# A change to a kernel

A Trainium2 kernel in raw Bass for eight cores. Each change is traced through the code before it is run; then its result is given, and at the end why.

## The inputs

From the reference program:

~~~python
kernel_name = 'mk_prb_d1_jaxref_2048_4ddb0f'
~~~

The reference program's inputs, by name, type and shape, before any split over the cores:

~~~text
L0_attn_x: float32 [4, 4096, 2048]
L0_attn_Wq: float32 [2048, 2048]
L0_attn_Wk: float32 [2048, 2048]
L0_attn_Wv: float32 [2048, 2048]
L0_attn_Wgk1: float32 [2048, 16]
L0_attn_Wgk2: float32 [16, 2048]
L0_attn_bgk2: float32 [2048]
L0_attn_Wg: float32 [2048, 2048]
L0_attn_gnorm_w: float32 [128]
L0_attn_Wo: float32 [2048, 2048]
L0_ffn_Wr: float32 [2048, 8]
L0_ffn_Wg: float32 [8, 2048, 1408]
L0_ffn_Wu: float32 [8, 2048, 1408]
L0_ffn_Wd: float32 [8, 1408, 2048]
L0_ffn_Sg: float32 [2048, 5632]
L0_ffn_Su: float32 [2048, 5632]
L0_ffn_Sd: float32 [5632, 2048]
L0_ffn_Wsg: float32 [2048, 1]
~~~

## The kernel

This version passes the check below. Parts that the changes do not touch are left out, as marked.

~~~python
import numpy as np
from contextlib import ExitStack
import ml_dtypes
import concourse.bass as bass
import concourse.mybir as mybir
from concourse.bass_utils import run_bass_kernel_spmd
F32 = mybir.dt.float32
BF16 = mybir.dt.bfloat16
I32 = mybir.dt.int32
AF = mybir.ActivationFunctionType
ALU = mybir.AluOpType
T = 2048
D = 2048
H = 16
DH = 128
NCH = T // 128
KB = D // 128
NT = T // 128
F = 1408
FB = F // 128
FS = 5632
NE = 8
NSH = FS // 128
TS = 256
NX = 23
SLOTS = NX * TS
NBLK = H + NSH
SKIP = float(1 << 20)
EPS = 1e-5
LNSCALE = float(np.log(np.float32(128.0) ** np.float32(-0.5)))
SQ128 = float(np.sqrt(np.float32(128.0)))
CZ, CEPS, CE128, CONE, CLN = 0, 1, 2, 3, 4
NU = NSH
NQ = 4 * NU
CONV_P, CONV_S = 1, 2
LN_Q, RT_Q, Z1_Q = 8, 20, 4
NPJ = 5
NV0 = 12
class Own:
    def __init__(self, eng, sem):
        self.eng, self.sem, self.n, self.last = eng, sem, {}, None
    def settle(self):
        if self.last:
            self.eng.wait_ge(*self.last)
    def done(self, inst, sem=None):
        sem = sem or self.sem
        self.n[sem.name] = self.n.get(sem.name, 0) + 1
        self.last = (sem, self.n[sem.name])
        return inst.then_inc(sem, 1)
class Groups:
    def __init__(self, kinds, by_v, by_s):
        self.at = {g: i for i, g in enumerate(kinds)}
        self.kinds = kinds
        self.v, self.s = [], []
        nv = ns = 0
        for (k, _h, _q) in kinds:
            nv += k in by_v
            ns += k in by_s
            self.v.append(nv)
            self.s.append(ns)
def pre_head(h):
    if h < H - 4:
        order = [("k", 0), ("z", 0), ("k", 1), ("z", 1), ("k", 2), ("z", 2), ("k", 3), ("z", 3)]
    else:
        order = [("k", 0), ("z", 0), ("k", 1), ("z", 1), ("z", 2), ("z", 3), ("k", 2), ("k", 3)]
    return [(kind, h + (kind == "z"), q) for kind, q in order if h + (kind == "z") < H]
def late_sums(h):
    return H - 4 < h < H
def pre_groups():
    out = [("z", 0, q) for q in range(4)] + [("v", -1, tb) for tb in range(NV0, NT)]
    for h in range(H):
        out += pre_head(h)
        if h < H - 4:
            out += [("v", h, j) for j in range(4)]
    return out
def seg_groups():
    out = [("z", 0, q) for q in range(4)] + [(k, 0, q) for k in "kv" for q in range(4)]
    for h in range(H):
        for q in range(4):
            if h + 1 < H:
                out.append(("z", h + 1, q))
            out.append(("q", h, q))
        for k in ("g", "k", "v") if h + 1 < H else ("g",):
            out += [(k, h + (k != "g"), q) for q in range(4)]
    return out
def build_nc():
    nc = bass.Bass("TRN2", target_bir_lowering=False)
    es = ExitStack()
    def din(name, shape, dt=F32):
        return nc.dram_tensor(name, list(shape), dt, kind="ExternalInput").ap()
    def sem(name):
        return es.enter_context(nc.semaphore(name))
# ... lines 93 to 105 left out
    wsg_h = din("wsg", (D, 1))
    egu_h = din("egu", (NE * FB * 128 * 2, KB * 128))
    ewd_h = din("ewd", (NE * F, D))
    sgu_h = din("sgu", (NSH, 128, 2 * KB * 128))
    wfin_h = din("wfin", (4, 128, NBLK * 512))
    y_out = nc.dram_tensor("y", [T, D], F32, kind="ExternalOutput").ap()
    def scratch(name, shape, dt):
        return nc.dram_tensor(name, list(shape), dt, kind="Internal").ap()
    act_hbm = scratch("act_scr", (NT, 128, NBLK, 128), BF16)
    xn_hbm = scratch("xn_scr", (T, D), BF16)
    xg_hbm = scratch("xg_scr", (SLOTS, D), BF16)
    ed_hbm = scratch("ed_scr", (NE * F, D), BF16)
    yo_hbm = [scratch(f"yo_scr{i}", (SLOTS, 512), F32) for i in range(4)]
    eye_f_c = nc.inline_tensor(np.eye(16, dtype=np.float32), "eye_f").ap()
    eye_b_c = nc.inline_tensor(np.eye(128, dtype=ml_dtypes.bfloat16), "eye_b").ap()
    triu_c = nc.inline_tensor(np.triu(np.ones((128, 128), np.float32)), "triu").ap()
    zeros_c = nc.inline_tensor(np.zeros((128, 512), np.float32), "zeros512").ap()
    rk0 = np.zeros((128, NT * 9), np.float32)
    for e in range(8):
        rk0[:, e::9] = e
    rank0_c = nc.inline_tensor(rk0, "rank0").ap()
    tri_c = nc.inline_tensor(np.triu(np.ones((128, 128)), 1).astype(ml_dtypes.bfloat16), "tri_c").ap()
    xio = np.arange(NX, dtype=np.float32)[None, :].repeat(128, 0)
    xiota_c = nc.inline_tensor(np.ascontiguousarray(xio), "xiota_c").ap()
    row = np.arange(128, dtype=np.float32)[:, None] + 128.0 * np.arange(FB, dtype=np.float32)[None, :]
    rowb_c = nc.inline_tensor(np.ascontiguousarray(row), "rowb_c").ap()
    const_ld, gnorm_ld, rt_ld, rk_ld = sem("const_ld"), sem("gnorm_ld"), sem("rt_ld"), sem("rk_ld")
    v_own, s_own = sem("v_own"), sem("s_own")
    cols_rdy, wsg_tr, wr9_rdy = sem("cols_rdy"), sem("wsg_tr"), sem("wr9_rdy")
    LN = [dict(x_ld=[sem(f"x_ld{b}{k}") for b in range(4 if k == "p" else 2)], mv=sem(f"ln_mv{k}"), rs=sem(f"ln_rs{k}"),
# ... lines 136 to 140 left out
    XP = dict(w_ld=[sem(f"xp_wld{i}") for i in range(3)], v_ld=[sem("xp_vld0"), sem("xp_vld1")],
              full=sem("xp_full"), pv=sem("xp_pv"), ps=sem("xp_ps"), ln=sem("xp_ln"),
              col=sem("xp_col"), e=sem("xp_e"), kt=sem("xp_kt"), kn=sem("xp_kn"), s_full=sem("xp_sfull"),
              s_in=sem("xp_sin"))
    SG = dict(w_ld=[sem(f"sg_wld{i}") for i in range(3)], full=sem("sg_full"), pv=sem("sg_pv"), ps=sem("sg_ps"),
              ln=sem("sg_ln"), col=sem("sg_col"), e=sem("sg_e"), tp_full=sem("sg_tpf"), tp_free=sem("sg_tpv"),
              su_full=sem("sg_suf"), su_free=sem("sg_suv"), state=sem("sg_state"))
    og_rs, rt_done = sem("og_rs"), sem("rt_done")
    og_st = [sem("og_st0"), sem("og_st1")]
    rt_sub, rt_exp = sem("rt_sub"), sem("rt_exp")
    ffg_full, ffu_full, ffs_done, ffh_done = sem("ffg_full"), sem("ffu_full"), sem("ffs_done"), sem("ffh_done")
    ff_ld = [sem(f"ff_ld{i}") for i in range(2)]
    ffh_st = [sem("ffh_st0"), sem("ffh_st1")]
    xn_st, zf_st, conv = sem("xn_st"), sem("zf_st"), sem("conv")
    sel_rdy, cnt_full, sc_ld, sc_st = sem("sel_rdy"), sem("cnt_full"), [sem("sc_ld0"), sem("sc_ld1")], sem("sc_st")
    xg_ld, xtr_full, xtr_free = [sem("xg_ld0"), sem("xg_ld1")], sem("xtr_full"), sem("xtr_free")
    egu_ld = [sem(f"egu_ld{i}") for i in range(FB)]
    ed_ld = sem("ed_ld")
    eg_full, eu_full, es_done, eh_done = sem("eg_full"), sem("eu_full"), sem("es_done"), sem("eh_done")
    ed_full, eo_done, yo_st = sem("ed_full"), sem("eo_done"), [sem("yo_st0"), sem("yo_st1")]
    wf_ld = [[sem(f"wf_ld{i}_{c}") for c in range(6)] for i in range(2)]
    act_ld, xr_ld = [sem(f"act_ld{i}") for i in range(3)], [sem(f"xr_ld{i}") for i in range(3)]
    yg_ld = [sem(f"yg_ld{i}") for i in range(3)]
    fa_full, fb_full, fa_add, fb_add, f_y = sem("fa_full"), sem("fb_full"), sem("fa_add"), sem("fb_add"), sem("f_y")
    y_st = [sem(f"y_st{i}") for i in range(3)]
    def sbl(name, shape, dt):
        return es.enter_context(nc.sbuf_tensor(name, list(shape), dt, side="left"))
# ... lines 168 to 172 left out
    idx_w = sbl("idx_w", (128, NX * FB), I32)
    idx_gu = [sbl(f"idx_gu{i}", (128, NX * FB), I32) for i in range(2)]
    gate2 = sbl("gate2", (128, NT * 2), F32)
    sgate_n = sbl("sgate_n", (128, NT), F32)
    xnT_es = ExitStack()
    def sbx(name, shape, dt):
        return xnT_es.enter_context(nc.sbuf_tensor(name, list(shape), dt, side="left"))
# ... lines 180 to 189 left out
    def on(stack):
        return lambda name, shape, dt: stack.enter_context(nc.sbuf_tensor(name, list(shape), dt, side="right"))
    rs0, rsI, rsX, rsP, rsFF, rs1, rsLN, rsAT, rsW, rsB = (ExitStack() for _ in range(10))
    sb = on(rs0)
    xt = [sb("xt0", (128, D), F32), sb("xt1", (128, D), F32)]
    sb = on(rsI)
# ... lines 196 to 198 left out
    sb = on(rsX)
# ... lines 200 to 203 left out
    sb = on(rsP)
# ... lines 205 to 215 left out
    sb = on(rsFF)
# ... lines 217 to 219 left out
    sb = on(rsLN)
# ... lines 221 to 244 left out
    sb = on(rs1)
# ... lines 246 to 260 left out
    sb = on(rsAT)
# ... lines 262 to 264 left out
    SbfAll = sb("SbfAll", (128, NCH * 128), BF16)
    oscp = [sb(f"oscp{i}", (128, 1024), BF16) for i in range(2)]
    ogh = [sb(f"ogh{i}", (128, 1024), BF16) for i in range(2)]
    rsAT.close()
    rs1.close()
    xnT_es.close()
    rsFF.close()
    rs0.close()
    sb = on(rsW)
    eguw = [sb(f"eguw{i}", (128, 2 * KB * 128), BF16) for i in range(FB)]
    edw = sb("edw", (128, FB * D), BF16)
    xgl = [sb(f"xgl{i}", (128, 2 * D), BF16) for i in range(2)]
    xgT = [sb(f"xgT{i}", (128, KB * TS), BF16) for i in range(2)]
    hx = [sb(f"hx{i}", (128, FB * TS), BF16) for i in range(2)]
    sgx = [sb(f"sgx{i}", (128, TS), F32) for i in range(2)]
    yo = [sb(f"yo{i}", (128, D), F32) for i in range(2)]
    rsW.close()
    sb = on(rsB)
    wfin = [sb("wfin0", (128, NBLK * 512), BF16)]
    actl = [sb("actl0", (128, NBLK * 128), BF16)]
    wfin.append(sb("wfin1", (128, NBLK * 512), BF16))
    actl += [sb(f"actl{i}", (128, NBLK * 128), BF16) for i in (1, 2)]
    xr = [sb(f"xr{i}", (128, 512), F32) for i in range(3)]
    yg = [sb(f"yg{i}", (128, 2 * 512), F32) for i in range(3)]
    fo = [sb(f"fo{i}", (128, 512), F32) for i in range(3)]
    ps_ff = [es.enter_context(nc.psum_tensor(f"ps_ff{i}", [128, 512], F32)) for i in range(2)]
    with ExitStack() as p:
        ps_hi = [p.enter_context(nc.psum_tensor(f"ps_hi{i}", [128, 1024], BF16)) for i in range(2)]
        ps_z1 = [p.enter_context(nc.psum_tensor("ps_z1p", [16, 2048], F32))]
    with ExitStack() as p:
        ps_hs = [p.enter_context(nc.psum_tensor(f"ps_hs{i}", [128, 1024], BF16)) for i in range(2)]
        ps_lo = [p.enter_context(nc.psum_tensor(f"ps_lo{i}", [128, 1024], BF16)) for i in range(2)]
        ps_lg = p.enter_context(nc.psum_tensor("ps_lg", [128, 512], F32))
        ps_cnt = p.enter_context(nc.psum_tensor("ps_cnt", [128, 512], F32))
    with ExitStack() as p:
        ps_z1.append(p.enter_context(nc.psum_tensor("ps_z1s", [16, 2048], F32)))
    with ExitStack() as p:
        ps_pj = ps_ff + [p.enter_context(nc.psum_tensor(f"ps_pj{i}", [128, 512], F32)) for i in range(NPJ - 2)]
        ps_kt = [p.enter_context(nc.psum_tensor(f"ps_kt{i}", [128, 1024], BF16)) for i in range(2)]
        ps_S = p.enter_context(nc.psum_tensor("ps_S", [128, 512], F32))
    with ExitStack() as p:
        pj = [p.enter_context(nc.psum_tensor(f"ps_p{i}s", [128, 512], F32)) for i in range(2)]
        su = [p.enter_context(nc.psum_tensor(f"ps_su{i}s", [128, 512], F32)) for i in range(2)]
        tp = [p.enter_context(nc.psum_tensor(f"ps_tp{i}", [128, 1024], BF16)) for i in range(2)]
    with ExitStack() as p:
        ps_xt = [p.enter_context(nc.psum_tensor(f"ps_xt{i}", [128, 1024], BF16)) for i in range(2)]
        ps_xg = [p.enter_context(nc.psum_tensor(f"ps_xg{i}", [128, 512], F32)) for i in range(2)]
        ps_xu = [p.enter_context(nc.psum_tensor(f"ps_xu{i}", [128, 512], F32)) for i in range(2)]
    ps_xd = ps_ff
    with ExitStack() as p:
        ps_fa = [p.enter_context(nc.psum_tensor(f"ps_fa{i}", [128, 512], F32)) for i in range(3)]
        ps_fb = [p.enter_context(nc.psum_tensor(f"ps_fb{i}", [128, 512], F32)) for i in range(3)]
    GR = [Groups(pre_groups(), "zk", "v"), Groups(seg_groups(), "zkq", "gv")]
    def su_at(h, r):
        return 12 * h + r
    def tp_at(h, r):
        return 6 * h + r
    W_ORDER = [("k", 0), ("v", 0)] + [(kind, h + (kind in "kv")) for h in range(H) for kind in "qgkv"
                                      if h + (kind in "kv") < H]
    W_AT = {w: i for i, w in enumerate(W_ORDER)}
    W_H = {"q": wq_h, "k": wk_h, "v": wv_h, "g": wgate_h}
    FQ = [(n % 2, n // 2) if n < LN_Q else (n // 4, n % 4) for n in range(NQ)]
    UFIRST = {u: n for n, (u, q) in enumerate(FQ) if q == 0}
    ULAST = {u: n for n, (u, q) in enumerate(FQ) if q == 3}
    NHQ = [(NQ - RT_Q - Z1_Q) // H + (h < (NQ - RT_Q - Z1_Q) % H) for h in range(H)]
    HEADQ = [RT_Q + Z1_Q + sum(NHQ[:h]) for h in range(H + 1)]
    PHASE_END = {
# ... lines 332 to 338 left out
    def phase_wait(eng, n):
        for full, value in PHASE_END[n]:
            eng.wait_ge(full, value)
    def pe_hi(t, k, i):
        L, ps = LN[k], (ps_hi, ps_hs)[k]
# ... lines 344 to 355 left out
    def pe_lo(t, i):
        L = LN[1]
        t.wait_ge(L["lo"], i + 1)
        for half in range(2):
            if i:
                t.wait_ge(L["lcp"], 2 * (i - 1) + half + 1)
            for j in range(8):
                kb = half * 8 + j
                last = t.transpose(ps_lo[half][:, j * 128:(j + 1) * 128], xlo[i % 2][:, kb * 128:(kb + 1) * 128],
                                   eye_bs[:, :])
            last.then_inc(L["ltr"], 1)
    def pe_logits(t, i):
        L = LN[1]
        t.wait_ge(L["cps"], 2 * (i + 1))
        o = ps_lg[:, i * 18:(i + 1) * 18]
        for kb in range(KB):
            hi = xnT[:, kb * T + i * 128: kb * T + (i + 1) * 128]
            t.matmul(o, hi, wr18[:, kb * 18:(kb + 1) * 18], start=(kb == 0), stop=False)
        t.wait_ge(L["lcp"], 2 * (i + 1))
        for kb in range(KB):
            last = t.matmul(o[:, 0:9], loT[i % 2][:, kb * 128:(kb + 1) * 128], wr18[:, kb * 18:kb * 18 + 9],
                            start=False, stop=(kb == KB - 1))
        last.then_inc(L["lg"], 1)
    def pe_z1(t, k, n):
        for kb in range(KB):
            last = t.matmul(ps_z1[k][0:16, n * 512:(n + 1) * 512], wgk1_b[:, kb * 16:(kb + 1) * 16],
                            xnT[:, kb * T + n * 512: kb * T + (n + 1) * 512],
                            start=(kb == 0), stop=(kb == KB - 1))
        return last
    def pe_xpj(t, g):
        if g >= NPJ:
            if GR[0].kinds[g - NPJ][0] == "v":
                t.wait_ge(XP["ps"], GR[0].s[g - NPJ])
            else:
                t.wait_ge(XP["pv"], GR[0].v[g - NPJ])
        return ps_pj[g % NPJ][:, :]
    def pe_xz(t, h, q):
        o = pe_xpj(t, GR[0].at[("z", h, q)])
        t.matmul(o, wgk2_b[0:17, h * DH:(h + 1) * DH], z1b[0:17, q * 512:(q + 1) * 512],
                 start=True, stop=True).then_inc(XP["full"], 1)
    def pe_xk(t, h, q):
        o = pe_xpj(t, GR[0].at[("k", h, q)])
        for kb in range(KB):
            off = kb * T + q * 512
            last = t.matmul(o, wkr[h % 3][:, kb * 128:(kb + 1) * 128], xnT[:, off:off + 512],
                            start=(kb == 0), stop=(kb == KB - 1))
        last.then_inc(XP["full"], 1)
    def pe_v0(t, tb):
        if tb == 0:
            t.wait_ge(XP["v_ld"][0], 16)
        elif tb >= 2:
            t.wait_ge(v0_rdy, tb - 1)
        t.wait_ge(LN[0]["cpv"], tb + 1)
        t.wait_ge(LN[0]["cps"], tb + 1)
        for kb in range(KB):
            off = kb * T + tb * 128
            last = t.matmul(ps_ff[tb % 2][:, :], xnT[:, off:off + 128], wv4[0][:, kb * 512:(kb + 1) * 512],
                            start=(kb == 0), stop=(kb == KB - 1))
        last.then_inc(v0_full, 1)
    def pe_xv(t, key, hg, tb):
        o = pe_xpj(t, GR[0].at[key])
        for kb in range(KB):
            off = kb * T + tb * 128
            last = t.matmul(o, xnT[:, off:off + 128], wv4[hg % 2][:, kb * 512:(kb + 1) * 512],
                            start=(kb == 0), stop=(kb == KB - 1))
        last.then_inc(XP["full"], 1)
    def pe_xt_k(t, h, half):
        if h:
            t.wait_ge(XP["kn"], 2 * (h - 1) + half + 1)
        t.wait_ge(XP["pv"], GR[0].v[GR[0].at[("k", h, 2 * half + 1)]])
        for j in range(8):
            c = half * 8 + j
            last = t.transpose(ps_kt[half][:, j * 128:(j + 1) * 128], kwp[:, c * 128:(c + 1) * 128], eye_bs[:, :])
        last.then_inc(XP["kt"], 1)
    def pe_xs(t, h, half):
        if half == 0 and h:
            t.wait_ge(XP["s_in"], h)
        t.wait_ge(XP["kn"], 2 * h + half + 1)
        for j in range(8):
            c = half * 8 + j
            off = c * 512 + (h % 4) * 128
            last = t.matmul(ps_S[:, 0:128], kwn[:, c * 128:(c + 1) * 128], vnat4[(h // 4) % 2][:, off:off + 128],
                            start=(c == 0), stop=(c == NCH - 1))
        if half:
            last.then_inc(XP["s_full"], 1)
# ... lines 441 to 465 left out
    def pe_spj(t, key):
        g = GR[1].at[key]
        if g >= 2:
            if GR[1].kinds[g - 2][0] in "gv":
                t.wait_ge(SG["ps"], GR[1].s[g - 2])
            else:
                t.wait_ge(SG["pv"], GR[1].v[g - 2])
        return pj[g % 2][:, :]
    def pe_z(t, h, q):
        if h >= H:
            return
        o = pe_spj(t, ("z", h, q))
        t.matmul(o, wgk2_b[0:17, h * DH:(h + 1) * DH], z1b[0:17, q * 512:(q + 1) * 512],
                 start=True, stop=True).then_inc(SG["full"], 1)
    def pe_proj(t, kind, h, q):
        if h >= H:
            return
        w = W_AT[(kind, h)]
        t.wait_ge(SG["w_ld"][w % 3], 16 * (w // 3 + 1))
        o = pe_spj(t, (kind, h, q))
        for kb in range(KB):
            off = kb * T + q * 512
            last = t.matmul(o, wring[w % 3][:, kb * 128:(kb + 1) * 128], xnT[:, off:off + 512],
                            start=(kb == 0), stop=(kb == KB - 1))
        last.then_inc(SG["full"], 1)
    def pe_tp(t, n, src, off):
        if n >= 2:
            t.wait_ge(SG["tp_free"], n - 1)
        for j in range(8):
            last = t.transpose(tp[n % 2][:, j * 128:(j + 1) * 128], src[:, off + j * 128:off + (j + 1) * 128],
                               eye_bs[:, :])
        last.then_inc(SG["tp_full"], 1)
    def pe_vT(t, h, i):
        t.wait_ge(SG["ps"], GR[1].s[GR[1].at[("v", h, 2 * i + 1)]])
        pe_tp(t, tp_at(h, i), vT, 1024 * i)
    def pe_kT(t, h, i):
        t.wait_ge(SG["pv"], GR[1].v[GR[1].at[("k", h, 2 * i + 1)]])
        pe_tp(t, tp_at(h, 2 + i), kh, 1024 * i)
    def pe_oT(t, h, i):
        t.wait_ge(SG["su_free"], su_at(h, 8 + 2 * i + 1) + 1)
        pe_tp(t, tp_at(h, 4 + i), oscp[i], 0)
    def pe_U(t, h, r):
        m = su_at(h, r)
        t.wait_ge(SG["tp_free"], tp_at(h, 2 + r // 2) + 1)
        if m >= 2:
            t.wait_ge(SG["su_free"], m - 1)
        for c in range(4 * r, 4 * r + 4):
            part = slice(c * 128, (c + 1) * 128)
            last = t.matmul(su[m % 2][:, (c % 4) * 128:(c % 4 + 1) * 128], khn[:, part], vnat[:, part],
                            start=True, stop=True)
        last.then_inc(SG["su_full"], 1)
    def pe_A(t, h, b):
        m = su_at(h, 4 + b)
        t.wait_ge(SG["pv"], GR[1].v[GR[1].at[("q", h, b)]])
        t.wait_ge(SG["su_free"], m - 1)
        for c in range(4 * b, 4 * b + 4):
            part = slice(c * 128, (c + 1) * 128)
            last = t.matmul(su[m % 2][:, (c % 4) * 128:(c % 4 + 1) * 128], kh[:, part], qh[:, part],
                            start=True, stop=True)
        last.then_inc(SG["su_full"], 1)
    def pe_O(t, h, b):
        m = su_at(h, 8 + b)
        t.wait_ge(SG["su_free"], max(m - 1, su_at(h, 4 + b) + 1))
        t.wait_ge(SG["state"], NCH * h + 4 * b + 4)
        for c in range(4 * b, 4 * b + 4):
            part = slice(c * 128, (c + 1) * 128)
            o = su[m % 2][:, (c % 4) * 128:(c % 4 + 1) * 128]
            t.matmul(o, atball[:, part], vnat[:, part], start=True, stop=False)
            last = t.matmul(o, qh[:, part], SbfAll[:, part], start=False, stop=True)
        last.then_inc(SG["su_full"], 1)
    def pe_head(t, h):
        def ff(i):
            if i < NHQ[h]:
                pe_ffn(t, HEADQ[h] + i)
# ... lines 540 to 594 left out
    def pe_xt(t, x):
        t.wait_ge(xg_ld[x % 2], 16 * (x // 2 + 1))
        for r in range(4):
            n = 4 * x + r
            if n >= 2:
                t.wait_ge(xtr_free, n - 1)
            for j in range(8):
                kb = (r % 2) * 8 + j
                off = (r // 2) * D + kb * 128
                last = t.transpose(ps_xt[n % 2][:, j * 128:(j + 1) * 128], xgl[x % 2][:, off:off + 128],
                                   eye_bs[:, :])
            last.then_inc(xtr_full, 1)
    def pe_gu(t, x):
        t.wait_ge(xtr_free, 4 * (x + 1))
        for fb in range(FB):
            r = FB * x + fb
            t.wait_ge(egu_ld[fb], 32 * (x + 1))
            for which, (full, free) in enumerate(((eg_full, es_done), (eu_full, eh_done))):
                o = (ps_xg, ps_xu)[which][r % 2]
                if r >= 2:
                    t.wait_ge(free, r - 1)
                for kb in range(KB):
                    w = (which * KB + kb) * 128
                    last = t.matmul(o[:, 0:TS], eguw[fb][:, w:w + 128], xgT[x % 2][:, kb * TS:(kb + 1) * TS],
                                    start=(kb == 0), stop=(kb == KB - 1))
                last.then_inc(full, 1)
    def pe_dn(t, x):
        t.wait_ge(eh_done, FB * (x + 1))
        t.wait_ge(ed_ld, 16 * FB * (x + 1))
        for g in range(8 * x, 8 * x + 8):
            sub, dc = (g % 8) // 4, g % 4
            if g >= 2:
                t.wait_ge(eo_done, g - 1)
            for fb in range(FB):
                last = t.matmul(ps_xd[g % 2][:, :], hx[x % 2][:, fb * TS + sub * 128: fb * TS + (sub + 1) * 128],
                                edw[:, fb * D + dc * 512: fb * D + (dc + 1) * 512],
                                start=(fb == 0), stop=(fb == FB - 1))
            last.then_inc(ed_full, 1)
    def tensor_program(t):
# ... lines 634 to 692 left out
        for g in range(4 * NT):
# ... lines 694 to 698 left out
            for b in range(NBLK):
                if tb == 0 and b % 10 == 0:
                    t.wait_ge(wf_ld[dc % 2][b // 10], 16 * (dc // 2 + 1))
                o, first, final = (ps_fa, 0, H - 1) if b < H else (ps_fb, H, NBLK - 1)
                last = t.matmul(o[g % 3][:, :], actl[g % 3][:, b * 128:(b + 1) * 128],
# ... lines 704 to 706 left out
    def ve_stats(v, dv, k, i):
        L, x = LN[k], xts[k]
        nb = len(x)
        v.wait_ge(L["x_ld"][i % nb], 16 * (i // nb + 1))
        dv.settle()
        for c in range(4):
            dv.done(v.bn_stats(bst[i % 2][:, 6 * c:6 * c + 6], x[i % nb][:, c * 512:(c + 1) * 512]))
        if i >= 2:
            v.wait_ge(L["hi"], i - 1)
        dv.settle()
        dv.done(v.bn_aggr(mv[i % 2][:, 0:2], bst[i % 2][:, :]), L["mv"])
    def ve_ln_pre(v, dv):
        L = LN[0]
# ... lines 720 to 731 left out
    def ve_xnf(v, dv, i):
        m = mv[i % 2]
        v.wait_ge(LN[1]["rs"], i + 1)
        dv.settle()
        dv.done(v.tensor_scalar(xnf[:, :], xt[i % 2][:, :], m[:, 0:1], m[:, 2:3], ALU.subtract, ALU.mult),
                LN[1]["nm"])
    def ve_ln_seg(v, dv):
        L = LN[1]
# ... lines 740 to 754 left out
    def xnT_half(i, half):
        return xnT[:, :].rearrange("p (k m) -> p k m", k=KB)[:, half * 8:half * 8 + 8, i * 128:(i + 1) * 128]
    def ps_half(ps):
        return ps[:, :].rearrange("p (k m) -> p k m", k=8)
    def ve_z1(v, dv, k):
        dv.settle()
        dv.done(v.memset(z1b[0:32, :], 1.0))
        v.wait_ge(z1_full, k + 1)
        dv.settle()
        dv.done(v.tensor_copy(z1b[0:16, :], ps_z1[k][0:16, :]), z1_rdy)
    def ve_xz(v, dv, h, q):
        g = GR[0].at[("z", h, q)]
        ps, part = ps_pj[g % NPJ], slice(q * 512, (q + 1) * 512)
        v.wait_ge(XP["full"], g + 1)
        if h:
            v.wait_ge(XP["e"], h)
        dv.settle()
        dv.done(v.tensor_scalar_min(zmGp[:, part], ps[:, :], 0.0))
        dv.settle()
        dv.done(v.scalar_tensor_tensor(zalp[:, part], zmGp[:, part], -2.0, ps[:, :], ALU.mult, ALU.add), XP["pv"])
    def ve_xk(v, dv, h, q):
        g, part = GR[0].at[("k", h, q)], slice(q * 512, (q + 1) * 512)
        v.wait_ge(XP["full"], g + 1)
        v.wait_ge(XP["e"], h + 1)
        if h:
            v.wait_ge(XP["kt"], 2 * h)
        dv.done(v.tensor_tensor(kwp[:, part], ps_pj[g % NPJ][:, :], Ep[:, part], ALU.mult), XP["pv"])
    def ve_xscan(v, dv, h):
        v.wait_ge(XP["ln"], h + 1)
        for s4 in range(4):
            part = slice(s4 * 512, (s4 + 1) * 512)
            init = 0.0 if s4 == 0 else zmGp[:, s4 * 512 - 1: s4 * 512]
            dv.settle()
            dv.done(v.tensor_tensor_scan(zmGp[:, part], zmGp[:, part], zalp[:, part], init, ALU.add, ALU.subtract))
        dv.settle()
        dv.done(v.tensor_scalar_mul(gtot[:, :], zmGp[:, T - 1:T], 1.0 / 16.0), XP["col"])
    def ve_xsum(v, dv, h):
        v.wait_ge(XP["s_full"], h + 1)
        dv.done(v.tensor_scalar_mul(S_in[:, h * DH:(h + 1) * DH], ps_S[:, 0:128], cols[:, CZ:CZ + 1]),
                XP["s_in"])
# ... lines 795 to 813 left out
    def ve_z(v, dv, h, q):
        if h >= H:
            return
        g, part = GR[1].at[("z", h, q)], slice(q * 512, (q + 1) * 512)
        ps = pj[g % 2]
        v.wait_ge(SG["full"], g + 1)
        if h:
            v.wait_ge(SG["e"], h)
        dv.settle()
        dv.done(v.tensor_scalar_min(zmG[:, part], ps[:, :], 0.0))
        dv.settle()
        dv.done(v.scalar_tensor_tensor(zal[:, part], zmG[:, part], -2.0, ps[:, :], ALU.mult, ALU.add), SG["pv"])
    def ve_scan(v, dv, h):
        if h >= H:
            return
        v.wait_ge(SG["ln"], h + 1)
        for s4 in range(4):
            part = slice(s4 * 512, (s4 + 1) * 512)
            init = 0.0 if s4 == 0 else zmG[:, s4 * 512 - 1: s4 * 512]
            dv.settle()
            dv.done(v.tensor_tensor_scan(zmG[:, part], zmG[:, part], zal[:, part], init, ALU.add, ALU.subtract))
    def ve_col(v, dv, h):
        if h >= H:
            return
        dv.settle()
        dv.done(v.tensor_copy(Rg[:, :], zmG[:, 63::128]))
        dv.settle()
        Rc = Rc2[h % 2]
        dv.done(v.tensor_copy(Rc[:, 0:1], Rg[:, 0:1]))
        dv.done(v.tensor_tensor(Rc[:, 1:16], Rg[:, 1:16], Rg[:, 0:15], ALU.subtract))
        G3 = zmG[:, :].rearrange("p (c m) -> p c m", c=NCH)
        dv.done(v.tensor_tensor(G3, G3, Rg[:, :].rearrange("p (c o) -> p c o", o=1).to_broadcast([128, NCH, 128]),
                                ALU.subtract), SG["col"])
    def ve_mul(v, dv, kind, h, q, out, e):
        if h >= H:
            return
        g, part = GR[1].at[(kind, h, q)], slice(q * 512, (q + 1) * 512)
        v.wait_ge(SG["e"], h + 1)
        v.wait_ge(SG["full"], g + 1)
        dv.done(v.tensor_tensor(out[:, part], pj[g % 2][:, :], e[:, part], ALU.mult), SG["pv"])
    def ve_tp(v, dv, n, out, i):
        v.wait_ge(SG["tp_full"], n + 1)
        dv.done(v.tensor_copy(out[:, i * 1024:(i + 1) * 1024], tp[n % 2][:, :]), SG["tp_free"])
    def ve_P(v, dv, h, r):
        m, Rc = su_at(h, r), Rc2[h % 2]
        v.wait_ge(SG["e"], h + 1)
        v.wait_ge(SG["su_full"], m + 1)
        for c in range(4 * r, 4 * r + 4):
            prev = Sf[:, :] if c else S_in[:, h * DH:(h + 1) * DH]
            dv.settle()
            dv.done(v.tensor_scalar_mul(SbfAll[:, c * 128:(c + 1) * 128], prev, Rc[:, c:c + 1]), SG["state"])
            dv.done(v.scalar_tensor_tensor(Sf[:, :], prev, Rc[:, c:c + 1],
                                           su[m % 2][:, (c % 4) * 128:(c % 4 + 1) * 128], ALU.mult, ALU.add),
                    SG["su_free"] if c % 4 == 3 else None)
    def ve_mask(v, dv, h, b):
        m = su_at(h, 4 + b)
        v.wait_ge(SG["su_full"], m + 1)
        mask = triu_s[:, :].rearrange("p (o m) -> p o m", o=1).to_broadcast([128, 4, 128])
        dv.done(v.tensor_tensor(atball[:, b * 512:(b + 1) * 512].rearrange("p (c m) -> p c m", c=4),
                                su[m % 2][:, :].rearrange("p (c m) -> p c m", c=4), mask, ALU.mult), SG["su_free"])
    def ve_osc(v, dv, h, b):
        m = su_at(h, 8 + b)
        v.wait_ge(og_rs, 4 * h + b + 1)
        rs = rstdall[:, 4 * b:4 * b + 4].rearrange("p (c o) -> p c o", o=1).to_broadcast([128, 4, 128])
        dv.done(v.tensor_tensor(oscp[b // 2][:, (b % 2) * 512:(b % 2 + 1) * 512].rearrange("p (c m) -> p c m", c=4),
                                su[m % 2][:, :].rearrange("p (c m) -> p c m", c=4), rs, ALU.mult), SG["su_free"])
    def ve_og(v, dv, h, i):
        n = tp_at(h, 4 + i)
        v.wait_ge(SG["tp_full"], n + 1)
        v.wait_ge(SG["ps"], GR[1].s[GR[1].at[("g", h, 3)]])
        if h:
            v.wait_ge(og_st[i], 16 * h)
        dv.done(v.scalar_tensor_tensor(ogh[i][:, :], tp[n % 2][:, :], gnorm_c[:, 0:1],
                                       sgT[:, i * 1024:(i + 1) * 1024], ALU.mult, ALU.mult), SG["tp_free"])
    def ve_head(v, dv, h):
        def ff(i):
            if i < NHQ[h]:
                ve_ffn(v, dv, HEADQ[h] + i)
# ... lines 892 to 931 left out
    def ve_ffn(v, dv, n):
        u, q = FQ[n]
        v.wait_ge(ffs_done, n + 1)
        v.wait_ge(ffu_full, n + 1)
        if q == 0 and u >= 2:
            v.wait_ge(ffh_st[u % 2], 16 * (u // 2))
        dv.settle()
        dv.done(v.tensor_tensor(hsbF[u % 2][:, q * 512:(q + 1) * 512], ps_ff[1][:, :], sgilF[:, :],
                                ALU.mult), ffh_done)
    def ve_xt(v, dv, x):
        for r in range(4):
            n = 4 * x + r
            v.wait_ge(xtr_full, n + 1)
            if r == 0 and x >= 2:
                v.wait_ge(eu_full, FB * (x - 1))
            dst = xgT[x % 2][:, :].rearrange("p (k m) -> p k m", k=KB)[
                :, (r % 2) * 8:(r % 2) * 8 + 8, (r // 2) * 128:(r // 2 + 1) * 128]
            dv.done(v.tensor_copy(dst, ps_xt[n % 2][:, :].rearrange("p (k m) -> p k m", k=8)), xtr_free)
# ... lines 950 to 992 left out
        def v3(a):
            return a.rearrange("p (t e) -> p t e", e=8)
# ... lines 995 to 1049 left out
        for fb in range(FB):
# ... lines 1051 to 1055 left out
    def vector_program(v):
# ... lines 1057 to 1098 left out
        for x in range(NX):
            for fb in range(FB):
                r = FB * x + fb
                v.wait_ge(es_done, r + 1)
                v.wait_ge(eu_full, r + 1)
                if fb == 0 and x >= 2:
                    v.wait_ge(ed_full, 8 * (x - 1))
# ... lines 1106 to 1126 left out
    def sc_rs(s, sc, k, i):
        m = mv[i % 2]
        s.wait_ge(LN[k]["mv"], i + 1)
        sc.settle()
        sc.done(s.activation(m[:, 2:3], m[:, 1:2], AF.Ln, bias=cols[:, CEPS:CEPS + 1]))
        sc.settle()
        sc.done(s.activation(m[:, 2:3], m[:, 2:3], AF.Exp, scale=-0.5), LN[k]["rs"])
    def sc_ln_pre(s, sc):
        L = LN[0]
# ... lines 1136 to 1150 left out
    def sc_hi_seg(s, sc, i):
        L = LN[1]
        s.wait_ge(L["nm"], i + 1)
        if i >= 2:
            s.wait_ge(L["tr"], 2 * (i - 1))
            s.wait_ge(L["lo"], i - 1)
            s.wait_ge(xn_st, 16 * (i - 1))
        sc.done(s.copy(xhi[i % 2][:, :], xnf[:, :]), L["hi"])
    def sc_lo_evac(s, sc, i):
        L = LN[1]
        for half in range(2):
            s.wait_ge(L["ltr"], 2 * i + half + 1)
            if half == 0 and i >= 2:
                s.wait_ge(L["lg"], i - 1)
            sc.done(s.copy(loT[i % 2][:, half * 1024:(half + 1) * 1024], ps_lo[half][:, :]), L["lcp"])
    def sc_ln_seg(s, sc):
        L = LN[1]
# ... lines 1168 to 1184 left out
    def sc_xv(s, sc, key, hg, tb):
        g = GR[0].at[key]
        s.wait_ge(XP["full"], g + 1)
        if hg >= 2:
            s.wait_ge(XP["s_full"], 4 * (hg - 1))
        sc.done(s.copy(vnat4[hg % 2][:, tb * 512:(tb + 1) * 512], ps_pj[g % NPJ][:, :]), XP["ps"])
    def sc_xln(s, sc, h):
        s.wait_ge(XP["pv"], GR[0].v[GR[0].at[("z", h, 3)]])
        sc.settle()
        sc.done(s.activation(zalp[:, :], zalp[:, :], AF.Exp, scale=-1.0))
        sc.settle()
        sc.done(s.activation(zalp[:, :], zalp[:, :], AF.Ln, bias=cols[:, CONE:CONE + 1]), XP["ln"])
    def sc_xe(s, sc, h):
        s.wait_ge(XP["col"], h + 1)
        sc.settle()
        sc.done(s.activation(Ep[:, :], zmGp[:, :], AF.Exp, scale=-1.0 / 16.0, bias=gtot[:, :]), XP["e"])
# ... lines 1201 to 1219 left out
    def sc_ln(s, sc, h):
        if h >= H:
            return
        s.wait_ge(SG["pv"], GR[1].v[GR[1].at[("z", h, 3)]])
        sc.settle()
        sc.done(s.activation(zal[:, :], zal[:, :], AF.Exp, scale=-1.0))
        sc.settle()
        sc.done(s.activation(zal[:, :], zal[:, :], AF.Ln, bias=cols[:, CONE:CONE + 1]), SG["ln"])
    def sc_e(s, sc, h):
        if h >= H:
            return
        s.wait_ge(SG["col"], h + 1)
        sc.done(s.activation(Rc2[h % 2][:, :], Rc2[h % 2][:, :], AF.Exp, scale=1.0 / 16.0))
        sc.done(s.activation(E2[:, :], zmG[:, :], AF.Exp, scale=-1.0 / 16.0))
        sc.done(s.activation(E1[:, :], zmG[:, :], AF.Exp, scale=1.0 / 16.0, bias=cols[:, CLN:CLN + 1]), SG["e"])
    def sc_g(s, sc, h, q):
        g = GR[1].at[("g", h, q)]
        s.wait_ge(SG["full"], g + 1)
        if h:
            s.wait_ge(SG["tp_free"], tp_at(h - 1, 5) + 1)
        sc.done(s.activation(sgT[:, q * 512:(q + 1) * 512], pj[g % 2][:, :], AF.Silu), SG["ps"])
    def sc_v(s, sc, h, q):
        if h >= H:
            return
        g = GR[1].at[("v", h, q)]
        s.wait_ge(SG["full"], g + 1)
        sc.done(s.copy(vT[:, q * 512:(q + 1) * 512], pj[g % 2][:, :]), SG["ps"])
    def sc_sq(s, sc, h, b):
# ... lines 1248 to 1260 left out
        def ff(i):
            if i < NHQ[h]:
                sc_ffn(s, sc, HEADQ[h] + i)
# ... lines 1264 to 1281 left out
    def sc_ffn(s, sc, n):
        s.wait_ge(ffg_full, n + 1)
        if n:
            s.wait_ge(ffh_done, n)
        sc.settle()
        sc.done(s.activation(sgilF[:, :], ps_ff[0][:, :], AF.Silu), ffs_done)
    def scalar_program(s):
# ... lines 1289 to 1316 left out
        for x in range(NX):
# ... lines 1318 to 1323 left out
            for g in range(8 * x, 8 * x + 8):
                b, dc = (g // 4) % 2, g % 4
                s.wait_ge(ed_full, g + 1)
                if x and dc == 0:
                    s.wait_ge(yo_st[b], 64 * x)
                sc.done(s.copy(yo[b][:, dc * 512:(dc + 1) * 512], ps_xd[g % 2][:, :]), eo_done)
    def gp_w(g, kind, h):
        if h >= H:
            return
        w = W_AT[(kind, h)]
        if w >= 3:
            g.wait_ge(SG["full"], GR[1].at[W_ORDER[w - 3] + (3,)] + 1)
        g.dma_start(wring[w % 3][:, :], W_H[kind][h, :, :]).then_inc(SG["w_ld"][w % 3], 16)
    def gp_ffn(g, n0, n1):
        for n in range(n0, n1):
            u, q = FQ[n]
            if q == 0:
                for ul in ((0, 1) if u == 0 else (u + 1,)):
                    if ul >= NU:
                        continue
                    if ul >= 2:
                        g.wait_ge(ffu_full, ULAST[ul - 2] + 1)
                    g.dma_start(wguB[ul % 2][:, :], sgu_h[ul, :, :]).then_inc(ff_ld[ul % 2], 16)
    NCONV = NE * FB // 2
    def gp_conv(g, n0, n1):
        for m in range(n0, min(n1, NCONV)):
            rows = slice(m * 256, (m + 1) * 256)
            g.dma_start(ed_hbm[rows, :], ewd_h[rows, :]).then_inc(conv, 16)
    def gp_dispatch(g, tb):
        g.wait_ge(sc_ld[tb % 2], 16 * (tb // 2 + 1))
        for j in range(2):
            g.indirect_dma_start(xg_hbm[:, :], bass.IndirectOffsetOnAxis(ap=idx_s[:, 2 * tb + j:2 * tb + j + 1], axis=0),
                                 xd[tb % 2][:, :], None).then_inc(sc_st, 16)
    def gp_wfin(g, d, c):
        part = slice(c * 5120, (c + 1) * 5120)
        g.dma_start(wfin[d % 2][:, part], wfin_h[d, :, part]).then_inc(wf_ld[d % 2][c], 16)
    def gpsimd_program(g):
        last_row = g.alloc_register("last_row")
        g.reg_mov(last_row, NE * F - 1)
        last_half = g.alloc_register("last_half")
        g.reg_mov(last_half, 2 * NE * F - 1)
        g.dma_start(wrf[:, :].rearrange("p (kb e) -> p kb e", kb=KB),
                    wr_h.rearrange("(kb p) e -> p kb e", p=128)).then_inc(rt_ld, 16)
        g.dma_start(wsgT[:, :], wsg_h.rearrange("(kb p) o -> kb (p o)", p=128)).then_inc(rt_ld, 16)
        g.dma_start(wgk1_b[:, :].rearrange("p (kb e) -> p kb e", kb=KB),
                    wgk1_h.rearrange("(kb p) e -> p kb e", p=128)).then_inc(rt_ld, 16)
        g.dma_start(wgk2_b[0:16, :], wgk2_h).then_inc(rt_ld, 16)
        g.dma_start(wgk2_b[16:17, :], bgk2_h.rearrange("(o d) -> o d", o=1)).then_inc(rt_ld, 16)
        g.dma_start(wv4[0][:, :], wv4_h[0, :, :]).then_inc(XP["v_ld"][0], 16)
        g.wait_ge(LN[0]["hi"], 12)
        g.dma_start(wkr[0][:, :], wk_h[0, :, :]).then_inc(XP["w_ld"][0], 16)
# ... lines 1375 to 1378 left out
        for h in range(H):
            if h in (0, 4):
                hg = 2 + h // 4
                g.wait_ge(XP["full"], GR[0].at[("v", 4 * (hg - 2) - 1, 3) if hg > 2 else ("v", -1, NT - 1)] + 1)
                g.dma_start(wv4[hg % 2][:, :], wv4_h[hg, :, :]).then_inc(XP["v_ld"][hg % 2], 16)
            gp_conv(g, CONV_P * h, CONV_P * (h + 1))
            if h + 3 < H:
                g.wait_ge(XP["full"], GR[0].at[("k", h, 3)] + 1)
                g.dma_start(wkr[h % 3][:, :], wk_h[h + 3, :, :]).then_inc(XP["w_ld"][h % 3], 16)
        phase_wait(g, 3)
        gp_ffn(g, 0, RT_Q)
        phase_wait(g, 5)
        g.wait_ge(zf_st, 16 * 46)
        gp_w(g, "k", 0)
        gp_w(g, "v", 0)
        gp_ffn(g, RT_Q, RT_Q + Z1_Q)
        g.wait_ge(xn_st, 16 * NT)
        for h in range(H):
            gp_w(g, "q", h)
            gp_w(g, "g", h)
            gp_ffn(g, HEADQ[h], HEADQ[h] + 2)
            gp_w(g, "k", h + 1)
            gp_dispatch(g, h)
            gp_conv(g, CONV_P * H + CONV_S * h, CONV_P * H + CONV_S * h + 1)
            gp_ffn(g, HEADQ[h] + 2, HEADQ[h] + 5)
            gp_w(g, "v", h + 1)
            gp_ffn(g, HEADQ[h] + 5, HEADQ[h] + 8)
            gp_conv(g, CONV_P * H + CONV_S * h + 1, CONV_P * H + CONV_S * h + 2)
            gp_ffn(g, HEADQ[h] + 8, HEADQ[h + 1])
        phase_wait(g, 8)
        g.wait_ge(og_st[0], 16 * H)
        g.wait_ge(og_st[1], 16 * H)
        g.wait_ge(ffh_st[0], 16 * (NU // 2))
        g.wait_ge(ffh_st[1], 16 * (NU // 2))
        for x in range(NX):
            for fb in range(FB):
                r = FB * x + fb
                if x:
                    g.wait_ge(eu_full, r - FB + 1)
                for i in range(2):
                    g.indirect_dma_start(eguw[fb][:, i * KB * 128:(i + 1) * KB * 128], None, egu_h[:, :],
                                         bass.IndirectOffsetOnAxis(ap=idx_gu[i][:, r:r + 1], axis=0),
                                         bounds_check=last_half, oob_is_err=False).then_inc(egu_ld[fb], 16)
            if x == 0:
                g.wait_ge(conv, 16 * NCONV)
            else:
                g.wait_ge(ed_full, 8 * x)
            for fb in range(FB):
                r = FB * x + fb
                g.indirect_dma_start(edw[:, fb * D:(fb + 1) * D], None, ed_hbm[:, :],
                                     bass.IndirectOffsetOnAxis(ap=idx_w[:, r:r + 1], axis=0),
                                     bounds_check=last_row, oob_is_err=False).then_inc(ed_ld, 16)
        g.wait_ge(eu_full, FB * NX)
        for q in range(4 * NT):
            dc, tb = q // NT, q % NT
            if q == 0:
                for c in range(6):
                    gp_wfin(g, 0, c)
                phase_wait(g, 9)
                g.wait_ge(yo_st[0], 64 * NX)
                g.wait_ge(yo_st[1], 64 * NX)
            if dc < 3 and tb < 12 and tb % 2 == 0:
                if dc and tb == 0:
                    g.wait_ge(fb_full, NT * dc)
                gp_wfin(g, dc + 1, tb // 2)
            if q >= 3:
                g.wait_ge(fb_add, q - 2)
            for j in range(2):
                g.indirect_dma_start(yg[q % 3][:, j * 512:(j + 1) * 512], None, yo_hbm[dc][:, :],
                                     bass.IndirectOffsetOnAxis(ap=idx_s[:, 2 * tb + j:2 * tb + j + 1], axis=0)
                                     ).then_inc(yg_ld[q % 3], 16)
    def sy_ln(y, k, src):
        L = LN[k]
        for i in range(NT):
            nb = len(xts[k])
            if i >= nb:
                y.wait_ge((L["hi"], L["nm"])[k], i - nb + 1)
            y.dma_start(xts[k][i % nb][:, :], src[i * 128:(i + 1) * 128, :]).then_inc(L["x_ld"][i % nb], 16)
            if k and i:
                sy_xn(y, i - 1)
        if k:
            sy_xn(y, NT - 1)
    def sy_xn(y, i):
        y.wait_ge(LN[1]["hi"], i + 1)
        y.dma_start(xn_hbm[i * 128:(i + 1) * 128, :], xhi[i % 2][:, :]).then_inc(xn_st, 16)
    def sy_ffn(y, n0, n1):
        for n in range(n0, n1):
            u, q = FQ[n]
            if q == 3:
                y.wait_ge(ffh_done, n + 1)
                y.dma_start(act_hbm[:, :, H + u, :].rearrange("t p m -> p t m"),
                            hsbF[u % 2][:, :].rearrange("p (t m) -> p t m", t=NT)).then_inc(ffh_st[u % 2], 16)
    def sy_xd(y, tb):
        if tb >= NT:
            return
        if tb >= 2:
            y.wait_ge(sc_st, 32 * (tb - 1))
        y.dma_start(xd[tb % 2][:, :], xn_hbm[tb * 128:(tb + 1) * 128, :]).then_inc(sc_ld[tb % 2], 16)
    def sy_og(y, h, i):
        y.wait_ge(SG["tp_free"], tp_at(h, 4 + i) + 1)
        y.dma_start(act_hbm[8 * i:8 * i + 8, :, h, :].rearrange("t p m -> p t m"),
                    ogh[i][:, :].rearrange("p (t m) -> p t m", t=8)).then_inc(og_st[i], 16)
    def sy_act(y, g):
        y.dma_start(actl[g % 3][:, :].rearrange("p (b m) -> p b m", b=NBLK),
                    act_hbm[g % NT, :, :, :]).then_inc(act_ld[g % 3], 16)
    def sync_program(y):
        y.dma_start(eye_fs[:, :], eye_f_c).then_inc(const_ld, 16)
        y.dma_start(eye_bs[:, :], eye_b_c).then_inc(const_ld, 16)
        y.dma_start(triu_s[:, :], triu_c).then_inc(const_ld, 16)
        y.dma_start(zeros_s[:, :], zeros_c).then_inc(const_ld, 16)
        y.dma_start(cols[:, CZ:CZ + 1], zcol_h).then_inc(const_ld, 16)
        y.dma_start(gnorm_c[:, 0:1], gnw_h.rearrange("(p o) -> p o", o=1)).then_inc(gnorm_ld, 16)
        sy_ln(y, 0, xpre)
        for i in range(SLOTS // 128):
            y.dma_start(xg_hbm[i * 128:(i + 1) * 128, :].rearrange("p (a d) -> p a d", a=2),
                        zeros_s[:, :].rearrange("p (o d) -> p o d", o=1).to_broadcast([128, 2, 512]).bitcast(BF16)
                        ).then_inc(zf_st, 16)
        y.wait_ge(LN[0]["hi"], NT)
        sy_ln(y, 1, xseg)
# ... lines 1498 to 1501 left out
        y.dma_start(rowb[:, :], rowb_c).then_inc(rk_ld, 16)
        sy_ffn(y, 0, RT_Q)
        phase_wait(y, 5)
        y.wait_ge(xn_st, 16 * NT)
        sy_xd(y, 0)
        sy_ffn(y, RT_Q, RT_Q + Z1_Q)
        for h in range(H):
            sy_xd(y, h + 1)
            sy_ffn(y, HEADQ[h], HEADQ[h] + 8)
            sy_og(y, h, 0)
            sy_ffn(y, HEADQ[h] + 8, HEADQ[h] + 9)
            sy_og(y, h, 1)
            sy_ffn(y, HEADQ[h] + 9, HEADQ[h + 1])
        phase_wait(y, 8)
        y.wait_ge(sc_st, 32 * NT)
        for b in range(2):
            y.wait_ge(og_st[b], 16 * H)
            y.wait_ge(ffh_st[b], 16 * (NU // 2))
        for x in range(NX + 1):
            if x < NX:
                if x >= 2:
                    y.wait_ge(xtr_full, 4 * (x - 1))
                y.dma_start(xgl[x % 2][:, :].rearrange("p (a d) -> p a d", a=2),
                            xg_hbm[x * TS:(x + 1) * TS, :].rearrange("(a p) d -> p a d", p=128)
                            ).then_inc(xg_ld[x % 2], 16)
            if x == NX:
                y.wait_ge(eu_full, FB * NX)
                sy_act(y, 0)
            if x:
                for b in range(2):
                    y.wait_ge(eo_done, 8 * (x - 1) + 4 * b + 4)
                    r0 = (x - 1) * TS + b * 128
                    for dc in range(4):
                        y.dma_start(yo_hbm[dc][r0:r0 + 128, :],
                                    yo[b][:, dc * 512:(dc + 1) * 512]).then_inc(yo_st[b], 16)
        phase_wait(y, 9)
        for b in range(2):
# ... lines 1539 to 1559 left out
        def _(t):
            tensor_program(t)
        @block.vector
        def _(v):
            vector_program(v)
        @block.scalar
        def _(s):
            scalar_program(s)
        @block.gpsimd
        def _(g):
            gpsimd_program(g)
        @block.sync
        def _(y):
            sync_program(y)
# ... lines 1574 to 1576 left out
_NC_CACHE = []
def kernel(**inputs):
    x = np.ascontiguousarray(np.asarray(inputs["L0_attn_x"], dtype=np.float32))
    B, L, _ = x.shape
# ... lines 1581 to 1583 left out
    def arr(name):
        return np.asarray(inputs[name], np.float32)
    def heads(w):
        return np.ascontiguousarray(w.reshape(KB, 128, H, DH).transpose(2, 1, 0, 3)).reshape(H, 128, KB * DH)
    def pairs(g, u, nb):
        w = np.stack([g, u]).reshape(2, KB, 128, nb, 128)
        return np.ascontiguousarray(w.transpose(3, 2, 0, 1, 4)).reshape(nb, 128, 2 * KB * 128)
# ... lines 1591 to 1625 left out
~~~

## The check

Each version is built for the chip and then run in the instruction-level simulator with its race detector on. The run must end, and the outputs must be finite and agree with the reference within bounds. A version can fail by a data race, a semaphore race, a deadlock, NaN or inf, wrong values, a read of memory that it has not written, or a refusal by the build. The simulator fills memory that was never written with NaN and refuses most reads of bytes that still belong to an earlier tile.

## Change 1, to the kernel above

~~~diff
--- before.py
+++ after.py
@@ -114,6 +114,7 @@
     act_hbm = scratch("act_scr", (NT, 128, NBLK, 128), BF16)
     xn_hbm = scratch("xn_scr", (T, D), BF16)
     xg_hbm = scratch("xg_scr", (SLOTS, D), BF16)
+    wf_hbm = scratch("wf_scr", (4, 128, NBLK * 512), BF16)
     ed_hbm = scratch("ed_scr", (NE * F, D), BF16)
     yo_hbm = [scratch(f"yo_scr{i}", (SLOTS, 512), F32) for i in range(4)]
     eye_f_c = nc.inline_tensor(np.eye(16, dtype=np.float32), "eye_f").ap()
@@ -151,7 +152,7 @@
     ffg_full, ffu_full, ffs_done, ffh_done = sem("ffg_full"), sem("ffu_full"), sem("ffs_done"), sem("ffh_done")
     ff_ld = [sem(f"ff_ld{i}") for i in range(2)]
     ffh_st = [sem("ffh_st0"), sem("ffh_st1")]
-    xn_st, zf_st, conv = sem("xn_st"), sem("zf_st"), sem("conv")
+    xn_st, zf_st, conv, wf_conv = sem("xn_st"), sem("zf_st"), sem("conv"), sem("wf_conv")
     sel_rdy, cnt_full, sc_ld, sc_st = sem("sel_rdy"), sem("cnt_full"), [sem("sc_ld0"), sem("sc_ld1")], sem("sc_st")
     xg_ld, xtr_full, xtr_free = [sem("xg_ld0"), sem("xg_ld1")], sem("xtr_full"), sem("xtr_free")
     egu_ld = [sem(f"egu_ld{i}") for i in range(FB)]
@@ -271,13 +272,17 @@
     rsFF.close()
     rs0.close()
     sb = on(rsW)
-    eguw = [sb(f"eguw{i}", (128, 2 * KB * 128), BF16) for i in range(FB)]
-    edw = sb("edw", (128, FB * D), BF16)
-    xgl = [sb(f"xgl{i}", (128, 2 * D), BF16) for i in range(2)]
-    xgT = [sb(f"xgT{i}", (128, KB * TS), BF16) for i in range(2)]
+    eguw = [sb(f"eguw{i}", (128, 2 * KB * 128), BF16) for i in range(2)]
     hx = [sb(f"hx{i}", (128, FB * TS), BF16) for i in range(2)]
     sgx = [sb(f"sgx{i}", (128, TS), F32) for i in range(2)]
-    yo = [sb(f"yo{i}", (128, D), F32) for i in range(2)]
+    yo = [sb("yo0", (128, D), F32)]
+    gap = sb("gap", (128, 2560), BF16)
+    xgl = [sb("xgl0", (128, 2 * D), BF16)]
+    eguw += [sb(f"eguw{i}", (128, 2 * KB * 128), BF16) for i in range(2, FB)]
+    edw = sb("edw", (128, FB * D), BF16)
+    xgl.append(sb("xgl1", (128, 2 * D), BF16))
+    xgT = [sb(f"xgT{i}", (128, KB * TS), BF16) for i in range(2)]
+    yo.append(sb("yo1", (128, D), F32))
     rsW.close()
     sb = on(rsB)
     wfin = [sb("wfin0", (128, NBLK * 512), BF16)]
@@ -1354,14 +1359,24 @@
         for j in range(2):
             g.indirect_dma_start(xg_hbm[:, :], bass.IndirectOffsetOnAxis(ap=idx_s[:, 2 * tb + j:2 * tb + j + 1], axis=0),
                                  xd[tb % 2][:, :], None).then_inc(sc_st, 16)
+    def gp_wfconv(g, n0, n1):
+        for n in range(n0, n1):
+            d, part = n // 6, slice(n % 6 * 5120, (n % 6 + 1) * 5120)
+            g.dma_start(wf_hbm[d, :, part], wfin_h[d, :, part]).then_inc(wf_conv, 16)
     def gp_wfin(g, d, c):
         part = slice(c * 5120, (c + 1) * 5120)
-        g.dma_start(wfin[d % 2][:, part], wfin_h[d, :, part]).then_inc(wf_ld[d % 2][c], 16)
+        g.dma_start(wfin[d % 2][:, part], wf_hbm[d, :, part]).then_inc(wf_ld[d % 2][c], 16)
     def gpsimd_program(g):
         last_row = g.alloc_register("last_row")
         g.reg_mov(last_row, NE * F - 1)
         last_half = g.alloc_register("last_half")
         g.reg_mov(last_half, 2 * NE * F - 1)
+        def gp_gu(g, x, fb):
+            r = FB * x + fb
+            for i in range(2):
+                g.indirect_dma_start(eguw[fb][:, i * KB * 128:(i + 1) * KB * 128], None, egu_h[:, :],
+                                     bass.IndirectOffsetOnAxis(ap=idx_gu[i][:, r:r + 1], axis=0),
+                                     bounds_check=last_half, oob_is_err=False).then_inc(egu_ld[fb], 16)
         g.dma_start(wrf[:, :].rearrange("p (kb e) -> p kb e", kb=KB),
                     wr_h.rearrange("(kb p) e -> p kb e", p=128)).then_inc(rt_ld, 16)
         g.dma_start(wsgT[:, :], wsg_h.rearrange("(kb p) o -> kb (p o)", p=128)).then_inc(rt_ld, 16)
@@ -1404,7 +1419,12 @@
             gp_w(g, "v", h + 1)
             gp_ffn(g, HEADQ[h] + 5, HEADQ[h] + 8)
             gp_conv(g, CONV_P * H + CONV_S * h + 1, CONV_P * H + CONV_S * h + 2)
+            gp_wfconv(g, 3 * h // 2, 3 * (h + 1) // 2)
             gp_ffn(g, HEADQ[h] + 8, HEADQ[h + 1])
+            if h == H - 1:
+                g.wait_ge(SG["e"], H)
+                for fb in range(2):
+                    gp_gu(g, 0, fb)
         phase_wait(g, 8)
         g.wait_ge(og_st[0], 16 * H)
         g.wait_ge(og_st[1], 16 * H)
@@ -1412,13 +1432,10 @@
         g.wait_ge(ffh_st[1], 16 * (NU // 2))
         for x in range(NX):
             for fb in range(FB):
-                r = FB * x + fb
                 if x:
-                    g.wait_ge(eu_full, r - FB + 1)
-                for i in range(2):
-                    g.indirect_dma_start(eguw[fb][:, i * KB * 128:(i + 1) * KB * 128], None, egu_h[:, :],
-                                         bass.IndirectOffsetOnAxis(ap=idx_gu[i][:, r:r + 1], axis=0),
-                                         bounds_check=last_half, oob_is_err=False).then_inc(egu_ld[fb], 16)
+                    g.wait_ge(eu_full, FB * (x - 1) + fb + 1)
+                if x or fb >= 2:
+                    gp_gu(g, x, fb)
             if x == 0:
                 g.wait_ge(conv, 16 * NCONV)
             else:
@@ -1432,6 +1449,7 @@
         for q in range(4 * NT):
             dc, tb = q // NT, q % NT
             if q == 0:
+                g.wait_ge(wf_conv, 16 * 24)
                 for c in range(6):
                     gp_wfin(g, 0, c)
                 phase_wait(g, 9)
@@ -1478,6 +1496,10 @@
         y.wait_ge(SG["tp_free"], tp_at(h, 4 + i) + 1)
         y.dma_start(act_hbm[8 * i:8 * i + 8, :, h, :].rearrange("t p m -> p t m"),
                     ogh[i][:, :].rearrange("p (t m) -> p t m", t=8)).then_inc(og_st[i], 16)
+    def sy_xg(y, x):
+        y.dma_start(xgl[x % 2][:, :].rearrange("p (a d) -> p a d", a=2),
+                    xg_hbm[x * TS:(x + 1) * TS, :].rearrange("(a p) d -> p a d", p=128)
+                    ).then_inc(xg_ld[x % 2], 16)
     def sy_act(y, g):
         y.dma_start(actl[g % 3][:, :].rearrange("p (b m) -> p b m", b=NBLK),
                     act_hbm[g % NT, :, :, :]).then_inc(act_ld[g % 3], 16)
@@ -1508,6 +1530,10 @@
         for h in range(H):
             sy_xd(y, h + 1)
             sy_ffn(y, HEADQ[h], HEADQ[h] + 8)
+            if h == H - 1:
+                y.wait_ge(SG["full"], GR[1].at[("g", h, 3)] + 1)
+                y.wait_ge(sc_st, 32 * NT)
+                sy_xg(y, 0)
             sy_og(y, h, 0)
             sy_ffn(y, HEADQ[h] + 8, HEADQ[h] + 9)
             sy_og(y, h, 1)
@@ -1521,9 +1547,8 @@
             if x < NX:
                 if x >= 2:
                     y.wait_ge(xtr_full, 4 * (x - 1))
-                y.dma_start(xgl[x % 2][:, :].rearrange("p (a d) -> p a d", a=2),
-                            xg_hbm[x * TS:(x + 1) * TS, :].rearrange("(a p) d -> p a d", p=128)
-                            ).then_inc(xg_ld[x % 2], 16)
+                if x:
+                    sy_xg(y, x)
             if x == NX:
                 y.wait_ge(eu_full, FB * NX)
                 sy_act(y, 0)
~~~

### Trace

1. The diff in order.
- `wf_hbm`: new bf16 DRAM scratch, (4, 128, 30720).
- `wf_conv`: new semaphore.
- `rsW`: new allocation order, plus `gap` of 5120 bytes per partition.
- `gp_wfconv`: 24 DRAM-to-DRAM pieces; `gp_wfin` now reads `wf_hbm`.
- `gp_gu`: the gate/up gather becomes a helper, and x=0, fb=0 and 1 are issued at the end of head 15 behind `SG["e"]`.
- The expert loop skips those two gathers.
- `q == 0` gains a wait on `wf_conv`.
- `sy_xg`: the `xgl` load becomes a helper; x=0 moves into head 15 behind `SG["full"]` and `sc_st`.

2. `wf_hbm` coverage. `gp_wfconv(g, 3 * h // 2, 3 * (h + 1) // 2)` gives h=0: 0..1, h=1: 1..3, h=8: 12..13, h=15: 22..24. That is 24 pieces, d = 0..3, each with six slices of 5120; 6 x 5120 = 30720 = 60 x 512. `g.wait_ge(wf_conv, 16 * 24)` asks for 384, the full sum, so no partial count can pass it. Every byte of `wf_hbm` is written before `gp_wfin` reads it. The fp32-to-bf16 cast runs on the gpsimd queue, where the Trainium skill places casting DMAs.

3. Early gathers: counts. Two DMAs of 16 on `egu_ld[0]` give 32, matching `egu_ld[fb], 32 * (x + 1)` at x=0. The loop issues fb=2..10 at x=0, then everything at x=1..22. The wait `FB * (x - 1) + fb + 1` equals the old `r - FB + 1`: x=1, fb=0 gives 1; x=22, fb=10 gives 242. Both registers are set before the helper is called. The count closes.

4. Early gathers: memory. Right-side depths in bytes per partition, counted from the end where the stack starts: `eguw0` 0..8192, `eguw1` 8192..16384. While heads run, `rs0` still holds `xt0` and `xt1`, 8192 each, so these depths coincide. Could `xt` still be in use? Under the name `xt`, its printed readers are the layernorm functions on the vector engine. `SG["e"]` at 16 follows `SG["col"]` at 16, which the vector engine raises in `ve_col` for head 15 after `dv.settle()`. Layernorm sits before `phase_wait(g, 5)`. The place where `idx_gu` is written is in left-out lines of the router, so its order relative to `SG["e"]` cannot be read directly; the printed lines show no conflict.

5. `xgl0` early load. Depths of the new order: `hx0` 16384..22016, `hx1` ..27648, `sgx` ..29696, `yo0` ..37888, `gap` ..43008, `xgl0` 43008..51200. `rsFF` members `wguB` (2 x 8192), `hsbF` (2 x 4096) and `sgilF` (2048) would total 26624, the same span 16384..43008, so the early `xgl0` would lie at the start of `rs1`. The members of `rs1` are left out. The wait on the last `("g", 15, 3)` projection would fit the `wring` buffers, but that cannot be confirmed.

6. Could the sync insertion hang? It waits for `sc_st` 512, supplied by 16 dispatches of 32; `gp_dispatch(g, 15)` needs the `xd` load made by `sy_xd(y, 15)` in trip h=14. The head-15 `g` projection needs no store from `sy_og(y, 15, ...)`, since `ve_og` at h=15 waits for `16 * 15`, already issued by head 14. No cycle appears in the printed lines.

7. Space. The new `rsW` ends at 202752: after `xgl0` at 51200 come `eguw2..10` (73728) to 124928, `edw` (45056) to 169984, `xgl1` to 178176, `xgT` (16384) to 194560, `yo1` to 202752. The left-side total is not printed in full, so the fit cannot be formed. Growth is 5120 bytes.

8. What follows `rsW` at the same depths? `rsB` opens after `rsW.close()` and places `wfin0` first: 60 x 512 x 2 = 61440 bytes, depth 0..61440. Under the old order that span lay inside `eguw0..7`. Under the new order it covers `eguw0`, `eguw1`, `hx0`, `hx1`, `sgx`, `yo0`, `gap`, `xgl0`, `eguw2` and part of `eguw3`. Which waits precede the `wfin0` loads?

9. The gpsimd order is `g.wait_ge(eu_full, FB * NX)` (253), then the new `wf_conv` wait, then six `gp_wfin(g, 0, c)`, and only afterwards `phase_wait(g, 9)` and the two `yo_st` waits. The count 253 says the last up-projection matmul is done, which frees `eguw` and nothing further. The last earlier gpsimd wait on down projections is `ed_full, 8 * x` at x=22, value 176, meaning `pe_dn` for x=21 has finished.

10. Does anything still use `hx0` then? For x=22, `hx[22 % 2]` is `hx0`. `pe_dn(t, 22)` waits for `eh_done` at 253, and its eight groups then read `hx0`; the last `eh_done` product itself needs `eu_full` 253. So both the final write of `hx0` and all its reads for x=22 come after the very event that releases the `wfin0` load. No other semaphore ties them.

11. `yo0` likewise: the scalar engine copies groups 176..179 of x=22 into `yo[0]` after `ed_full` 177 and up, and sync stores it after `eo_done` 180. `wfin0` covers 29696..37888 too. `gp_wfin` slices are 10240 bytes, so several of the six land on `hx`, `sgx` and `yo0` whichever way depth maps to address. The `wf_conv` wait does not cover this, since those conversions were issued back in the heads.

12. `sy_act(y, 0)` writes `actl0`, depth 61440..76800, over `eguw3..5`; its `eu_full` 253 wait closes that one.

13. Weighing. The `wfin0` load against `hx0` and `yo0` of the last expert tile is unordered on every schedule: it is gated only by `eu_full` and `wf_conv`, while the `phase_wait` and `yo_st` waits that could protect it come after it. The unseen `rs1` order and space are only uncertain. The forecast is a data race in SBUF at the hand-over from the experts to the final matmul.

Verdict before the run: it fails with a data race (chance of passing: 4 in 100).

### Result

The version failed with a data race.

~~~text
RaceCondition: Single-core race (core 0)
WRITE(wfin0) without proper synchronization with prior op READ(yo0) that updates yo_st0 to 1360, but this WRITE only waited on yo_st0 >= 1344. Both are SDMA packets (numbered per (queue, engine) ring, over the whole run, in the order their producers registered them): prior is packets on HWDGE queue of SP (qSPDynamicHW) engines 0,1,2,3,4,5,6,7,8,9,10,11,12,13,14,15 (#387 on engine 0); current is packets on SWDGE queue 0 (qPoolDynamic) engines 0,1,2,3,4,5,6,7,8,9,10,11,12,13,14,15 (#994 on engine 0): different DMA queues, and nothing but a waited semaphore orders packets across queues. Remedy: w [cut]
Prior Instruction I-46951 :  SP DMACopy out=[dt.float32@yo_scr0_set+2752512:[[512, 128], [1, 512]]] in=[dt.float32@yo0_set:[[2048, 128], [1, 512]]] queue=qSPDynamicHW mode=Copy oob_is_err=True cce_op=AluOpType.bypass single_packet=False ant_dge_precooked=True  update:S[yo_st0]+=16
Current Instruction I-46000 :  PL DMACopy out=[dt.bfloat16@wfin0_set+10240:[[30720, 128], [1, 5120]]] in=[dt.bfloat16@wf_scr_set+10240:[[30720, 128], [1, 5120]]] queue=qPoolDynamic mode=Copy oob_is_err=True cce_op=AluOpType.bypass single_packet=False ant_dge_precooked=False  update:S[wf_ld0_2]+=16
~~~

## Trying a fix

Steps 8 to 11 found it. The WRITE is piece 2 of `wfin0`, bytes 20480..30720; mirrored depth puts `yo0` at 23552..31744. Count 1360 is tile 21's first store. Pieces 2 to 4 need final `ed_full` and `yo_st[0]`; pieces 0, 1, 5 need only `eu_full`.

~~~diff
--- before.py
+++ after.py
@@ -1451,8 +1451,11 @@
             if q == 0:
                 g.wait_ge(wf_conv, 16 * 24)
-                for c in range(6):
+                for c in (0, 1, 5):
+                    gp_wfin(g, 0, c)
+                g.wait_ge(ed_full, 8 * NX)
+                g.wait_ge(yo_st[0], 64 * NX)
+                for c in (2, 3, 4):
                     gp_wfin(g, 0, c)
                 phase_wait(g, 9)
-                g.wait_ge(yo_st[0], 64 * NX)
                 g.wait_ge(yo_st[1], 64 * NX)
             if dc < 3 and tb < 12 and tb % 2 == 0:
~~~

Pieces 0, 1 and 5 cover only `eguw0` to `eguw3`, `gap` and `xgl0`, finished at `eu_full` 253. Pieces 2 to 4 now follow `ed_full` 184, which ends the `hx` and `sgx` uses, and `yo_st0` 1472, which ends the `yo0` reads. Neither wait needs a `wfin0` load, so no cycle arises, and each `wf_ld` keeps its count. The left-out final-phase lines remain the risk, because the stopped run never reached them under the new layout. Chance of passing: 88 in 100.

The patched version passed the check.

The pass bears out the split: pieces 0, 1 and 5 keep their early issue, and pieces 2 to 4 follow the last uses of `hx0`, `hx1`, `sgx` and `yo0`. This cures the fault, and the price is that pieces 2 to 4 no longer overlap the last down projection and the `yo0` stores. Neither added wait was tested alone, and the patched version was not run on a chip. The end of the `sgx` uses rests partly on left-out vector lines.

## Why change 1 failed

The rule that decides the case is that a load into reused bytes has to wait for the last use, read or write, of every buffer that it covers, by an engine or by a DMA on another queue, stores included. In the base kernel the span of `wfin0` held only `eguw` buffers, which `eu_full` at 253 frees, so the six loads could go ahead of the `yo_st` waits. A chip is exposed too: the Trainium skill's DMA page says that only a completion semaphore orders DMAs, and these use different queues.

The trace in hindsight. Steps 8 to 11 decided it. One clause of step 9 is false: 253 does not free `eguw` "and nothing further". `pe_gu` waits for `xtr_free` at `4 * (x + 1)` before its matmuls, so by 253 `xgl0` and `xgT` have been read for the last time too, and the patched version relies on that when it issues piece 1 early. Step 11 names `yo0` stores of x=22, while the message names one of tile 21, which is also unordered, so the step was narrower than the fault. The `hx0` pair of step 10 follows from the code, but no message names it. Steps 4, 5 and 7 left doubts resting on left-out lines. The patched version keeps the stack order, its end at 202752 bytes, the early gathers and the early `xgl0` load, so its pass shows that the space fits and that the check accepts the `idx_gu` order and the `rs1` overlap.

To carry over. When buffers in a reused stack are reordered, recompute which old buffers each later buffer covers, and check that the waits ahead of each load cover the last read and the last write of every buffer under that load, stores by DMA included.
